# A change to a kernel

A Trainium2 kernel in raw Bass. Each change is traced through the code before it is run; then its result is given, and at the end why.

## The inputs

The reference program's inputs, by name, type and shape:

~~~text
x: float32 [8, 256, 256]
ctx_768: float32 [8, 120, 192]
L0_xattn_W_proj: float32 [192, 256]
L0_xattn_b_proj: float32 [256]
L0_xattn_g_state: float32 [256]
L0_xattn_beta_state: float32 [256]
L0_xattn_g_input: float32 [256]
L0_xattn_beta_input: float32 [256]
L0_xattn_g_out: float32 [256]
L0_xattn_beta_out: float32 [256]
L0_xattn_W_u: float32 [512, 256]
L0_xattn_b_u: float32 [256]
L0_xattn_W_r: float32 [512, 256]
L0_xattn_b_r: float32 [256]
L0_xattn_W_n: float32 [512, 256]
L0_xattn_b_n: float32 [256]
L1_xattn_ln1_g: float32 [256]
L1_xattn_ln1_b: float32 [256]
L1_xattn_a1_Wq: float32 [256, 1024]
L1_xattn_a1_Wk: float32 [256, 1024]
L1_xattn_a1_Wv: float32 [256, 1024]
L1_xattn_a1_Wo: float32 [1024, 256]
L1_xattn_a1_bo: float32 [256]
L1_xattn_ln2_g: float32 [256]
L1_xattn_ln2_b: float32 [256]
L1_xattn_a2_Wq: float32 [256, 1024]
L1_xattn_a2_Wk: float32 [192, 1024]
L1_xattn_a2_Wv: float32 [192, 1024]
L1_xattn_a2_Wo: float32 [1024, 256]
L1_xattn_a2_bo: float32 [256]
L1_xattn_ln3_g: float32 [256]
L1_xattn_ln3_b: float32 [256]
L1_xattn_ff_Wp: float32 [256, 2048]
L1_xattn_ff_bp: float32 [2048]
L1_xattn_ff_Wo: float32 [1024, 256]
L1_xattn_ff_bo: float32 [256]
~~~

## The kernel

This version passes the check below. Parts that the changes do not touch are left out, as marked.

~~~python
from collections import namedtuple
from contextlib import ExitStack
import concourse.bass as bass
from concourse import mybir
F32 = mybir.dt.float32
F32R = mybir.dt.float32r
ALU = mybir.AluOpType
ACT = mybir.ActivationFunctionType
AX = mybir.AxisListType
B, S, D = 8, 256, 256
SC, DC = 120, 192
HEADS, DH = 16, 64
PAIRS = HEADS // 2
FF = 1024
KT = D // 128
NT = S // 128
# ... lines 17 to 22 left out
VW = 2 * DH
DEEP = 4
# ... lines 25 to 34 left out
KTILES = {"L0_xattn_W_proj": 2, "L0_xattn_W_r": 4, "L0_xattn_W_u": 4, "L0_xattn_W_n": 4,
          "L1_xattn_a1_Wq": 2, "L1_xattn_a1_Wk": 2, "L1_xattn_a1_Wv": 2, "L1_xattn_a1_Wo": PAIRS,
          "L1_xattn_a2_Wq": 2, "L1_xattn_a2_Wk": 2, "L1_xattn_a2_Wv": 2, "L1_xattn_a2_Wo": PAIRS,
          "L1_xattn_ff_Wp": 2, "L1_xattn_ff_Wo": FF // 128}
NCOL = {w: D if w.startswith("L0") or w.endswith("Wo") else 2 * FF if w.endswith("Wp") else HEADS * DH for w in KTILES}
# ... lines 40 to 70 left out
STEPS = 2 * B * PAIRS
def phase_of(b):
    return (A1, A2, FFN)[b // B]
def products_until(b, g):
    if b < B:
        return PAIRS * b + g + 1
    return PAIRS * B + 6 * (b - B) + (2, 2, 3, 3, 5, 5, 6, 6)[g]
def key_product(b, c):
    return PAIRS * B + 6 * (b - B) + (1, 4)[c]
def query_product(b, c):
    return PAIRS * B + 6 * (b - B) + (2, 3, 5, 6)[c]
# ... lines 82 to 87 left out
def build(nc, x, ctx_p, weights, params, rows, ident_in, x1_dram, x2_dram, x3_dram, out):
    es = ExitStack()
    with es:
        def sb(name, shape, dt=F32, where=es):
            return where.enter_context(nc.sbuf_tensor(name, shape, dt))
        def sem(name):
            return es.enter_context(nc.semaphore(name))
# ... lines 95 to 160 left out
        with ExitStack() as l1:
# ... lines 162 to 168 left out
            ones = sb("ones", [128, S], where=l1)
            qkh = sb("qkT_hi", [128, PAIRS, 2, S], F32R, where=l1)
            qkl = sb("qkT_lo", [128, PAIRS, 2, S], F32R, where=l1)
            vv = sb("v_hi_lo", [128, NT, HEADS * VW], F32R, where=l1)
            p = sb("p", [128, 2, 2, NT * S], where=l1)
            pTh = sb("pT_hi", [128, 2, 2, NT * S], F32R, where=l1)
            pTl = sb("pT_lo", [128, 2, 2, NT * S], F32R, where=l1)
            rT = sb("rsumT", [128, DEEP, S], where=l1)
            of = sb("oT", [128, DEEP, S], where=l1)
            ob = sb("oT_low_values", [128, 2, S], where=l1)
            on = sb("oT_scaled", [128, S], where=l1)
            oh = sb("oT_hi", [128, PAIRS, S], F32R, where=l1)
            ol = sb("oT_lo", [128, PAIRS, S], F32R, where=l1)
# ... lines 182 to 184 left out
            xo = sb("x_out", [128, NT, D], where=l1)
            xin = sb("x_in", [128, NT, D], where=l1)
            xhat = sb("xhat", [128, NT, D], where=l1)
            hf = xhat
            hh = sb("hT_hi", [128, 2, KT, S], F32R, where=l1)
            hl = sb("hT_lo", [128, 2, KT, S], F32R, where=l1)
            mv1 = sb("mean_var_h", [128, NT, 2], where=l1)
            st61 = sb("bn6_h", [128, NT, 6], where=l1)
            rstd1 = sb("rstd_h", [128, NT], where=l1)
            kdh = qkh[:, :, 1, 0:2 * SC]
            kdl = qkl[:, :, 1, 0:2 * SC]
            gl = p[:, 0, 0, :].rearrange("p (a n) -> p a n", a=2)
            fu = p[:, 0, 1, :].rearrange("p (a n) -> p a n", a=2)
            fh = qkh[:, :, 0, :]
            fl = qkl[:, :, 0, :]
        bank = [es.enter_context(nc.psum_tensor(f"bank{i}", [128, 512], F32)) for i in range(8)]
        consts_in = sem("consts_in")
        passed = sem("passed")
        neg_half_ready = sem("neg_half_ready")
# ... lines 204 to 209 stand in the diff
        z = {n: sem("l0_" + n) for n in (
            "x_in0", "x_in1", "c_in0", "c_in1", "rows_in", "xT", "cT", "xT_full", "xT_hi", "xT_split", "cT_hi", "cT_split", "stats",
            "rstd", "xhat", "tokT", "tok", "tokT_hi", "tokT_split", "tok_full", "tok_hi", "tok_split", "scores",
            "negmax", "exp", "pT", "pT_hi", "pT_split", "routed", "rstats", "rrstd", "rhat", "psT", "ps_full",
            "ps_hi", "ps_split", "inT", "in_full", "in_hi", "in_split", "gate_r", "tanh_r", "rps", "rps_hi",
            "rps_split", "gate_u", "tanh_u", "kept", "gate_n", "cand", "new_step", "new", "new_tok", "ostats", "orstd",
            "ohat", "scaled", "out", "stored")}
        y = {n: sem("l1_" + n) for n in (
            "in", "xb", "stats", "rstd", "xhat", "hT", "h_full", "h_hi", "h_split", "out", "stored", "c_in", "cT",
            "cT_hi", "cT_lo", "qk", "qk_hi", "qk_lo", "v", "v_hi", "v_lo", "scores", "negmax", "exp", "rsum",
            "rsum_row0", "rsum_row1", "rT0", "rT1", "pT", "pT_hi", "pT_lo", "o", "o_low", "o_sum", "o_norm", "o_hi", "o_lo", "wo", "up", "gelu", "glu",
            "f_hi", "f_lo", "down")}
        NI = B // L0B
        LAST = NI - 1
        sums_dram = nc.dram_tensor("rsums_dram", (DEEP, 2, S), F32, kind="Internal").ap()
        def spread_until(G):
            return y[f"rT{G % 2}"], 32 * (G // 2 + 1)
        def out_banks(it):
            return (6, 7) if it == LAST else (1, 3)
# ... lines 229 to 246 left out
        def weights_hi(act, n):
            act.wait_ge(staged[n % STAGES], staged_until(n))
            src, dst = stage[:, n % STAGES, :].rearrange("p (a n) -> p a n", a=2), unit_of(WH, n)
            if UNITS[n].scaled:
                nc.scalar.mul(dst, src, DH ** -0.5).then_inc(w_hi_ready, 1)
            else:
                nc.scalar.copy(dst, src).then_inc(w_hi_ready, 1)
        def weights_lo(dve, n):
            dve.wait_ge(staged[n % STAGES], staged_until(n))
            dve.wait_ge(w_hi_ready, n + 1)
            src, dst, hi = stage[:, n % STAGES, :].rearrange("p (a n) -> p a n", a=2), unit_of(WL, n), unit_of(WH, n).bitcast(F32)
            if UNITS[n].scaled:
                nc.vector.scalar_tensor_tensor(out=dst, in0=src, scalar=DH ** -0.5, in1=hi,
                                               op0=ALU.mult, op1=ALU.subtract).then_inc(w_ready, 1)
            else:
                nc.vector.tensor_tensor(dst, src, hi, ALU.subtract).then_inc(w_ready, 1)
        def v_bank(b, c):
            if b == 0 and c in (0, 2):
                return bank[(4, 0, 3)[c]]
            return bank[7 if b < B or c == 0 else 3]
        def v_rows(b):
# ... lines 268 to 274 stand in the diff
        def first_c():
            return bank[4][:, :].rearrange("p (k n) -> p k n", k=KT)[:, :, 0:L0B * SC]
        def first_tokT():
            return bank[4][:, :].rearrange("p (k n) -> p k n", k=KT)[:, :, 0:L0B * SC]
        def c_bank(b):
            return bank[4 if b == B else 3]
        def c_hi(b):
            return (ch, ch2)[b % 2]
        def c_lo(b):
            return (cl, cl2)[b % 2]
        def c_src(b):
            return c_bank(b)[:, :].rearrange("p (k n) -> p k n", k=KT)[:, :, 0:SC]
        def k_bank(b, c):
            return bank[3 if c == 1 or b == B else 7]
        def k_src(b, c, e):
            return k_bank(b, c)[e * DH:(e + 1) * DH, 0:4 * SC].rearrange("p (g n) -> p g n", g=4)
        def k_dst(buf, c, e):
            return buf[e * DH:(e + 1) * DH, 4 * c:4 * c + 4, e * SC:(e + 1) * SC]
        def q_bank(b, c):
            return bank[7 if c == 0 and b == B else 3]
        def q_src(b, c):
            return q_bank(b, c)[:, :].rearrange("p (g n) -> p g n", g=2)
        def qk_bank(b, g):
            return bank[(2, 2, 5)[g] if b == 0 and g < 3 else 3]
        def qk_src(b, g):
            return qk_bank(b, g)[:, :].rearrange("p (a n) -> p a n", a=2)
# ... lines 301 to 307 stand in the diff
            if G < STEPS // 2:
                return score_bank(G, e)[:, t * S:(t + 1) * S]
            return score_bank(G, e)[:, t * S + e * SC:t * S + (e + 1) * SC]
        def cols_of(G):
            return S if G < STEPS // 2 else SC
        def apart(engine):
            engine.sem_inc(passed, 1)
        block = es.enter_context(nc.Block())
        @block.sync
        def _(sp):
            for a in (z, y):
                sp.sem_inc(a["stored"], 16)
            def batches(dram, first, n):
                return dram[bass.ds(first, n), :, :].rearrange("b (t p) d -> p (b t) d", p=128)
            def load_x(it):
                if it >= 2:
                    sp.wait_ge(z["xT"], it - 1)
                    sp.wait_ge(z["xhat"], it - 1)
                sp.dma_start(x0[:, it % 2, :, :], batches(x, it * L0B, L0B)).then_inc(z[f"x_in{it % 2}"], 16)
# ... lines 327 to 358 left out
                    sp.wait_ge(y["stored"], 16 * (b - B + 2))
                sp.dma_start(xin[:, :, :], batches(source[b // B], b % B, 1)).then_inc(y["in"], 16)
            def load_context(b):
                if b > B:
                    sp.wait_ge(y["cT"], b - B)
                csrc = ctx_p[bass.ds(b - B, 1), :, :].rearrange("b s d -> (b s) d")
                sp.dma_start(cin[:, 0:DC], csrc[:, 0:DC]).then_inc(y["c_in"], 16)
                sp.dma_start(cin[:, DC:D], csrc[:, 128:DC]).then_inc(y["c_in"], 16)
            def store(b):
                sp.wait_ge(y["out"], b + 1)
                sp.dma_start(batches(result[b // B], b % B, 1), xo[:, :, :]).then_inc(y["stored"], 16)
            def send_sums(G):
                sp.wait_ge(y["rsum"], G + 1)
                if G >= DEEP:
                    sp.wait_ge(*spread_until(G - DEEP))
                sp.dma_start(sums_dram[G % DEEP, :, :].rearrange("e (q t) -> q e t", t=NT),
                             rs[:, G % 2, :].rearrange("q (e t) -> q e t", e=2)).then_inc(y[f"rsum_row{G % 2}"], 16)
            def spread_sums(G):
                sp.wait_ge(y[f"rsum_row{G % 2}"], 16 * (G // 2 + 1))
# ... lines 378 to 384 stand in the diff
            store_first(0)
            sp.wait_ge(z["stored"], 16 * 2)
            load(0)
            sp.wait_ge(z["xhat"], NI)
            sp.wait_ge(z["xT"], NI)
            load_context(B)
            store_first(1)
            load(1)
            store_first(2)
            for G in range(STEPS):
                b, i = divmod(G, PAIRS)
                send_sums(G)
                if G >= 1:
                    spread_sums(G - 1)
                if G == 1:
                    store_first(LAST)
                if G == 3:
                    sp.wait_ge(z["stored"], 16 * (NI + 1))
                if i == 3 and b >= 1:
# ... lines 404 to 416 left out
            spread_sums(STEPS - 1)
# ... lines 418 to 424 left out
        def _(pool):
            nc.gpsimd.memset(neg_half[:, :], -0.5).then_inc(neg_half_ready, 1)
            pool.wait_ge(neg_half_ready, 1)
            def scale_and_shift(inv, var, shift, nm, stats, done, it):
# ... lines 429 to 431 left out
                nc.gpsimd.tensor_tensor(shift[:, :], nm[:, :], inv[:, :], ALU.mult).then_inc(done, 1)
# ... lines 433 to 440 left out
            def gain_out(it):
# ... lines 442 to 444 left out
                for t in range(L0T):
                    last = nc.gpsimd.tensor_tensor(x1o[:, t, :], x1o[:, t, :], row("L0_xattn_g_out"), ALU.mult)
# ... lines 447 to 461 left out
                    out_scale(it - 1)
                if front:
                    if it + 1 == LAST:
                        inverse_std(0)
                    routed_scale(it + 1)
                if it == LAST:
                    add_bias(0)
                if it >= 1:
                    gain_out(it - 1)
            def inverse_std(b):
                pool.wait_ge(y["stats"], (b + 1) * 3 * NT)
                nc.gpsimd.tensor_tensor(rstd1[:, :], mv1[:, :, 1], neg_half[:, 0:NT], ALU.pow
                                        ).then_inc(y["rstd"], 1)
            def add_bias(b):
                pool.wait_ge(y["in"], (b + 1) * 16)
                if b >= 2:
                    pool.wait_ge(y["out"], b - 1)
                nc.gpsimd.tensor_tensor(xb[:, b % 2, :, :], xin[:, :, :],
                                        row(phase_of(b).bias).unsqueeze(1).broadcast_to([128, NT, D]),
# ... lines 481 to 498 stand in the diff
                for n, k_ in enumerate((kdh, kdl)):
                    nc.gpsimd.memset(k_[0:DH, 4 * c:4 * c + 4, SC:2 * SC].bitcast(F32), 0.0).then_inc(zeros_step, 1)
                    pool.wait_ge(zeros_step, 4 * c + 2 * n + 1)
                    nc.gpsimd.memset(k_[DH:128, 4 * c:4 * c + 4, 0:SC].bitcast(F32), 0.0).then_inc(zeros_step, 1)
                    pool.wait_ge(zeros_step, 4 * c + 2 * n + 2)
                pool.sem_inc(zeros_ready, 1)
            def step(G):
                b, i = divmod(G, PAIRS)
                if b == B - 1 and i == 4:
# ... lines 508 to 519 stand in the diff
            state_scale(0)
            full_xT(0)
            routed_scale(0)
            for it in range(NI):
                first_layer(it)
            first_constants()
            out_scale(LAST)
            step(0)
            gain_out(LAST)
            for G in range(1, STEPS):
# ... lines 530 to 535 stand in the diff
                    add_bias(b + 1)
        @block.scalar
        def _(act):
            act.wait_ge(consts_in, 16 * 2)
            iu = KT * PCOLS.index("L0_xattn_b_u")
            nc.scalar.mul(half_b[:, :], pp[:, iu:iu + 2 * KT], 0.5).then_inc(half_b_ready, 1)
            act.wait_ge(half_b_ready, 1)
            def hi_xT(it):
                act.wait_ge(z["xT"], it + 1)
                if it >= 1:
                    act.wait_ge(z["xT_full"], it)
                for kt in range(KT):
                    nc.scalar.copy(xTh[:, kt, :], bank[(5, 0)[kt]][:, :]).then_inc(z["xT_hi"], 1)
            def hi_context(it):
                act.wait_ge(z["cT"], it + 1)
                nc.scalar.copy(cTh[:, :, :], first_c()).then_inc(z["cT_hi"], 1)
            def hi_tokensT(it):
                act.wait_ge(z["tokT"], it + 1)
                for m in range(KT):
# ... lines 555 to 673 left out
            def round_pT(G):
                if cols_of(G) == S:
                    for e in range(2):
                        act.wait_ge(y["pT"], 2 * G + e + 1)
                        nc.scalar.copy(pTh[:, G % 2, e, :], bank[4 + e][:, :]).then_inc(y["pT_hi"], 1)
                else:
                    act.wait_ge(y["pT"], 2 * G + 2)
                    nc.scalar.copy(pTh[0:SC, G % 2, :, 0:S], pT_both(G)).then_inc(y["pT_hi"], 2)
            def copy_low_values(G):
                act.wait_ge(y["o"], G + 1)
                if G >= 2:
                    act.wait_ge(y["o_sum"], G - 1)
                nc.scalar.copy(ob[0:DH, G % 2, :], o_bank(G)[DH:128, 0:S])
                nc.scalar.copy(ob[DH:128, G % 2, :], o_bank(G)[0:DH, S:2 * S]).then_inc(y["o_low"], 1)
# ... lines 688 to 701 left out
            def step_self(G):
                b, i = divmod(G, PAIRS)
# ... lines 704 to 715 left out
                if G >= 1:
                    copy_low_values(G - 1)
# ... lines 718 to 722 left out
                    round_self(b, i + 3)
                elif not turn:
                    round_self(b + 1, i - 5)
                elif i == 5:
                    round_keys(B, 0)
                elif i == 6:
                    round_queries(B, 1)
                if b == 0 and i in (0, 2, 4):
                    weights_hi(act, 9 + i // 2)
                if turn and i <= 2:
                    weights_hi(act, 12 + i)
                if turn and i >= 5:
                    weights_hi(act, 10 + i)
                if turn and i == 7:
                    round_context(B + 1)
            def step_cross(G):
                b, i = divmod(G, PAIRS)
                more = b + 1 < 2 * B
                if i == 5 and more:
# ... lines 742 to 748 stand in the diff
                if i == 3:
                    prepare(b + 1)
                if i == 0:
                    round_keys(b, 1)
                if i in (1, 2):
                    round_queries(b, i + 1)
                if i == 3:
                    round_values(b, 1)
                if i in (5, 6) and more:
                    round_queries(b + 1, i - 5)
                if b == B and i in (3, 4):
                    act.wait_ge(y["wo"], B)
                    weights_hi(act, 15 + i)
                if not more and i >= 3:
                    weights_hi(act, 17 + i)
                if i == 7 and b + 2 < 2 * B:
                    round_context(b + 2)
            def feed_forward(b):
                it = b - 2 * B
                for j in range(FF // 128):
                    act.wait_ge(y["up"], it * 8 + j + 1)
                    if 8 * it + j >= 2:
                        act.wait_ge(y["glu"], it * 8 + j - 1)
                    nc.scalar.activation(gl[:, j % 2, :], bank[j % 4][:, S:2 * S], ACT.Gelu,
                                         bias=pp[:, NPC - 8 + j:NPC - 7 + j]).then_inc(y["gelu"], 1)
# ... lines 774 to 780 stand in the diff
                    prepare(b + 1)
            def round_f(it, j):
                act.wait_ge(y["glu"], it * 8 + j + 1)
                if it >= 1:
                    act.wait_ge(y["down"], 8 * (it - 1) + j + 1)
                nc.scalar.copy(fh[:, j, :], fu[:, j % 2, :]).then_inc(y["f_hi"], 1)
            weights_hi(act, 0)
            hi_context(0)
            hi_xT(0)
            normalise_state(0)
            hi_tokensT(0)
            weights_hi(act, 1)
            state_gains(0)
            exp_first(0)
            hi_tokens(0)
            hi_pT(0)
            hi_context(1)
            weights_hi(act, 2)
            normalise_routed(0)
# ... lines 800 to 810 left out
            for G in range(1, STEPS // 2):
                step_self(G)
            for G in range(STEPS // 2, STEPS):
# ... lines 814 to 817 left out
        def _(dve):
# ... lines 819 to 829 left out
            def normalise(dst, src, stat, inv, n, done):
                for t in range(n):
                    nc.vector.tensor_scalar(dst(t), src(t), stat[:, t, 0:1], inv[:, t:t + 1],
                                            ALU.subtract, ALU.mult).then_inc(done, 1)
# ... lines 834 to 846 left out
            def state_stats(it):
# ... lines 848 to 851 left out
                nc.vector.tensor_scalar(negmx[:, :], mvx[:, :, 0], -1.0, None, ALU.mult)
# ... lines 853 to 882 left out
            def max_first(it):
# ... lines 884 to 887 left out
                nc.vector.tensor_scalar(nms0[:, :], nm0[:, :], D ** -0.5, None, ALU.mult).then_inc(z["negmax"], 1)
# ... lines 889 to 904 left out
            def routed_stats(it):
                nonlocal steps
                dve.wait_ge(z["exp"], it + 1)
                nc.vector.scalar_tensor_tensor(out=e2[:, :], in0=sum0[:, :], scalar=EPS, in1=sum0[:, :],
                                               op0=ALU.mult, op1=ALU.mult)
# ... lines 910 to 913 left out
                nc.vector.tensor_scalar(negm2[:, :], mv2[:, :, 0], -1.0, None, ALU.mult)
                nc.vector.tensor_tensor(ve2[:, :], mv2[:, :, 1], e2[:, :], ALU.add).then_inc(z["rstats"], 1)
            def out_stats(it):
# ... lines 917 to 920 left out
                nc.vector.tensor_scalar(negm[:, :], mv[:, :, 0], -1.0, None, ALU.mult)
                nc.vector.tensor_scalar(ve[:, :], mv[:, :, 1], 4.0 * EPS, None, ALU.add).then_inc(z["ostats"], 1)
            def reset_product(it):
                for m in range(KT):
                    dve.wait_ge(z["tanh_r"], it * KT + m + 1)
                    nc.vector.scalar_tensor_tensor(out=tr[:, m, :], in0=tr[:, m, :], scalar=1.0, in1=psf[:, m, :],
                                                   op0=ALU.add, op1=ALU.mult).then_inc(z["rps"], 1)
            def lo_reset(it):
                for m in range(KT):
                    dve.wait_ge(z["rps_hi"], it * KT + m + 1)
                    nc.vector.scalar_tensor_tensor(out=rpl[:, m, :], in0=tr[:, m, :], scalar=0.5,
                                                   in1=rph[:, m, :].bitcast(F32), op0=ALU.mult,
                                                   op1=ALU.subtract).then_inc(z["rps_split"], 1)
            def kept_state(it):
                dve.wait_ge(z["xT_full"], it + 1)
                for m in range(KT):
                    dve.wait_ge(z["tanh_u"], it * KT + m + 1)
                    last = nc.vector.scalar_tensor_tensor(out=keep[:, m, :], in0=tu[:, m, :], scalar=-1.0,
                                                          in1=xTf[:, it % 2, m, :], op0=ALU.add, op1=ALU.mult)
                last.then_inc(z["kept"], 1)
            def new_state(it):
                nonlocal steps
                dve.wait_ge(z["kept"], it + 1)
                for m in range(KT):
                    dve.wait_ge(z["cand"], it * KT + m + 1)
                    nc.vector.scalar_tensor_tensor(out=cand[:, m, :], in0=tu[:, m, :], scalar=1.0, in1=cand[:, m, :],
                                                   op0=ALU.add, op1=ALU.mult).then_inc(z["new_step"], 1)
# ... lines 948 to 996 left out
            def prepare_full(b, bk):
                dve.wait_ge(y["hT"], b + 1)
                for kt in range(KT):
                    nc.vector.tensor_scalar(hf[:, kt, :], bank[bk][:, kt * S:(kt + 1) * S],
                                            pcol(phase_of(b).gamma, kt), pcol(phase_of(b).beta, kt), ALU.mult, ALU.add
# ... lines 1002 to 1029 left out
                                     expsum[:, G % 2, :, :].rearrange("p t e -> p e t")
                                     ).then_inc(y["rsum"], 1)
            def pT_low(G):
                if cols_of(G) == S:
                    for e in range(2):
                        dve.wait_ge(y["pT_hi"], 2 * G + e + 1)
                        nc.vector.tensor_tensor(pTl[:, G % 2, e, :], bank[4 + e][:, :],
                                                pTh[:, G % 2, e, :].bitcast(F32),
                                                ALU.subtract).then_inc(y["pT_lo"], 1)
                else:
                    dve.wait_ge(y["pT_hi"], 2 * G + 2)
                    nc.vector.tensor_tensor(pTl[0:SC, G % 2, :, 0:S], pT_both(G),
                                            pTh[0:SC, G % 2, :, 0:S].bitcast(F32),
                                            ALU.subtract).then_inc(y["pT_lo"], 2)
            def add_low_values(G):
                dve.wait_ge(y["o_low"], G + 1)
                if G >= DEEP:
                    dve.wait_ge(y["o_norm"], G - DEEP + 1)
                nc.vector.tensor_tensor(of[0:DH, G % DEEP, :], o_bank(G)[0:DH, 0:S], ob[0:DH, G % 2, :],
# ... lines 1049 to 1054 stand in the diff
                if b == 0:
                    dve.wait_ge(z["stored"], 16 * (NI + 1))
                if b < 2 * B:
                    dve.wait_ge(y["wo"], b + 1)
                else:
                    dve.wait_ge(y["down"], 8 * (b - 2 * B + 1))
                for t in range(NT):
                    acc = bank[7][:, t * D:(t + 1) * D] if b < 2 * B else bank[7 - t][:, 0:D]
                    last = nc.vector.tensor_tensor(xo[:, t, :], acc, xb[:, b % 2, t, :], ALU.add)
                last.then_inc(y["out"], 1)
            def self_low(b, g):
                dve.wait_ge(y["qk_hi"], products_until(b, g))
                nc.vector.tensor_tensor(qkl[:, g, :, :], qk_src(b, g), qkh[:, g, :, :].bitcast(F32),
                                        ALU.subtract).then_inc(y["qk_lo"], 1)
            def keys_low(b, c):
                dve.wait_ge(y["qk_hi"], key_product(b, c))
                for e in range(2):
                    last = nc.vector.tensor_tensor(k_dst(kdl, c, e), k_src(b, c, e), k_dst(kdh, c, e).bitcast(F32),
                                                   ALU.subtract)
# ... lines 1074 to 1083 left out
            def step_self(G):
                b, i = divmod(G, PAIRS)
# ... lines 1086 to 1103 left out
                if G >= 1:
                    add_low_values(G - 1)
# ... lines 1106 to 1114 left out
                elif not turn:
                    self_low(b + 1, i - 5)
                elif i == 5:
                    keys_low(B, 0)
                elif i == 6:
                    queries_low(B, 1)
                if b == 0 and i in (0, 2, 4):
                    weights_lo(dve, 9 + i // 2)
                if turn and i <= 2:
                    weights_lo(dve, 12 + i)
                if turn and i >= 5:
                    weights_lo(dve, 10 + i)
                if turn and i == 7:
                    context_low(B + 1)
            def step_cross(G):
                b, i = divmod(G, PAIRS)
                more = b + 1 < 2 * B
                inverse_sums(G)
                if G + 1 < STEPS:
                    row_max(G + 1)
                if i == 2:
                    residual(b - 1)
                if i == 3:
                    prepare_full(b + 1, 7)
                if i == 5 and more:
# ... lines 1140 to 1146 stand in the diff
                if i == 1:
                    prepare_xhat(b + 1)
                if i == 4:
                    prepare_lo(b + 1)
                if i == 0:
                    keys_low(b, 1)
                if i in (1, 2):
                    queries_low(b, i + 1)
                if i == 3:
                    values_low(b, 1)
                if i in (5, 6) and more:
                    queries_low(b + 1, i - 5)
                if b == B and i in (3, 4):
                    weights_lo(dve, 15 + i)
                if not more and i >= 3:
                    weights_lo(dve, 17 + i)
                if i == 7 and b + 2 < 2 * B:
                    context_low(b + 2)
            def f_low(it, j):
                dve.wait_ge(y["f_hi"], it * 8 + j + 1)
                nc.vector.tensor_tensor(fl[:, j, :], fu[:, j % 2, :], fh[:, j, :].bitcast(F32),
                                        ALU.subtract).then_inc(y["f_lo"], 1)
            def feed_forward(b):
                it = b - 2 * B
                for j in range(FF // 128):
                    dve.wait_ge(y["gelu"], it * 8 + j + 1)
                    if 8 * it + j >= 2:
                        dve.wait_ge(y["f_lo"], it * 8 + j - 1)
                    nc.vector.scalar_tensor_tensor(out=fu[:, j % 2, :], in0=bank[j % 4][:, 0:S],
                                                   scalar=pp[:, NPC - 16 + j:NPC - 15 + j], in1=gl[:, j % 2, :],
# ... lines 1177 to 1185 stand in the diff
                        if j == 3:
                            prepare_stats(b + 1)
                        if j == 4:
                            prepare_xhat(b + 1)
                        if j == 7:
                            prepare_full(b + 1, 4)
                f_low(it, FF // 128 - 1)
                if b + 1 < 3 * B:
                    prepare_lo(b + 1)
                residual(b)
            state_stats(0)
            weights_lo(dve, 0)
            lo_context(0)
            lo_xT(0)
            lo_tokensT(0)
            weights_lo(dve, 1)
            max_first(0)
            lo_state(0)
            full_tokens(0)
# ... lines 1205 to 1219 left out
            for G in range(STEPS // 2):
                step_self(G)
            for G in range(STEPS // 2, STEPS):
# ... lines 1223 to 1226 left out
        def _(pe):
            def product(dst, terms):
                n = len(terms)
                for i, ((lh, ll), (rh, rl)) in enumerate(terms):
                    nc.tensor.matmul(dst, lh, rh, start=(i == 0), stop=False)
                    nc.tensor.matmul(dst, lh, rl, start=False, stop=False)
                    last = nc.tensor.matmul(dst, ll, rh, start=False, stop=(i == n - 1))
                return last
# ... lines 1235 to 1269 left out
            def first_tokens(it):
                pe.wait_ge(z["tokT_split"], it + 1)
                for c in range(L0B):
                    cc = slice(c * SC, (c + 1) * SC)
# ... lines 1274 to 1277 left out
            def first_scores(it):
# ... lines 1279 to 1282 left out
                for t in range(L0T):
                    tt, cc = slice(t * 128, (t + 1) * 128), slice(t // NT * SC, (t // NT + 1) * SC)
                    last = product(bank[2][:, t * 128:t * 128 + SC],
# ... lines 1286 to 1293 left out
            def first_routed(it):
# ... lines 1295 to 1301 left out
                for t in range(L0T):
                    tt = slice(t * 128, (t + 1) * 128)
                    last = product(bank[(1, 3)[t // 2]][:, t % 2 * D:(t % 2 + 1) * D],
# ... lines 1305 to 1423 left out
            def scores(G):
                b, g = divmod(G, PAIRS)
# ... lines 1426 to 1428 left out
                if 1 <= G < STEPS // 2:
                    pe.wait_ge(y["exp"], 2 * G - 1)
                if G >= STEPS // 2:
                    pe.wait_ge(y["exp"], max(STEPS, 2 * G - 2))
# ... lines 1433 to 1435 left out
                for t in range(NT):
                    tt = slice(t * 128, (t + 1) * 128)
                    if b < B:
                        for n, (lhs, rhs) in enumerate(((qkh, qkh), (qkh, qkl), (qkl, qkh))):
                            for e in range(2):
                                pr = slice(e * DH, (e + 1) * DH)
# ... lines 1442 to 1444 left out
                    else:
                        last = product(score_bank(G, 0)[:, t * S:t * S + 2 * SC],
                                       [((qkh[:, g, 0, tt], qkl[:, g, 0, tt]), (kdh[:, g, :], kdl[:, g, :]))])
                last.then_inc(y["scores"], 1)
            def transpose_p(G):
# ... lines 1450 to 1457 left out
                            pe.wait_ge(y["pT_lo"], 2 * G + e - 1)
                        for t in range(NT):
                            for j in range(NT):
                                last = nc.tensor.transpose(bank[4 + e][:, j * S + t * 128:j * S + (t + 1) * 128],
                                                           p[:, G % 2, e, t * S + j * 128:t * S + (j + 1) * 128],
                                                           ident[:, :])
                        last.then_inc(y["pT"], 1)
                else:
                    pe.wait_ge(y["pT_lo"], 2 * G - 1 if G == STEPS // 2 else 2 * G - 2)
                    for e in range(2):
                        pe.wait_ge(y["exp"], 2 * G + e + 1)
                        for t in range(NT):
                            last = nc.tensor.transpose(pT_both(G)[:, e, t * 128:(t + 1) * 128],
                                                       p[:, G % 2, e, t * SC:(t + 1) * SC], ident[:, :])
                    last.then_inc(y["pT"], 2)
            def weighted_values(G):
                b, g = divmod(G, PAIRS)
                cols = cols_of(G)
                r, tiles = min(cols, 128), NT if cols == S else 1
# ... lines 1477 to 1485 stand in the diff
                        vs = vv[0:r, j, (2 * g + e) * VW:(2 * g + e + 1) * VW]
                        pc = slice(j * S, (j + 1) * S)
                        nc.tensor.matmul(dst, vs, pTh[0:r, G % 2, e, pc], start=(j == 0), stop=False)
                        last = nc.tensor.matmul(dst, vs, pTl[0:r, G % 2, e, pc], start=False, stop=(j == tiles - 1))
                last.then_inc(y["o"], 1)
            def project_out(b, first, last_g):
                if first == 0:
                    if b == 2 * B - 1:
                        pe.wait_ge(y["h_full"], KT * (b + 2))
                    else:
                        pe.wait_ge(y["v_lo"], values_until(b + 1, 0))
                    if b % B == 0:
                        pe.wait_ge(w_ready, 12 if b == 0 else 20)
                for g in range(first, last_g):
                    pe.wait_ge(y["o_lo"], b * PAIRS + g + 1)
                    for t in range(NT):
                        tt = slice(t * 128, (t + 1) * 128)
                        wh, wl = wcols(phase_of(b).wo, g, 0, D)
                        dst = bank[7][:, t * D:(t + 1) * D]
                        nc.tensor.matmul(dst, oh[:, g, tt], wh, start=(g == 0 and t == 0), stop=False)
                        nc.tensor.matmul(dst, oh[:, g, tt], wl, start=False, stop=False)
                        last = nc.tensor.matmul(dst, ol[:, g, tt], wh, start=False,
                                                stop=(g == PAIRS - 1 and t == NT - 1))
                if last_g == PAIRS:
# ... lines 1510 to 1512 left out
            def project_self(b, g):
# ... lines 1514 to 1516 left out
                elif b == 0 and g == 2:
                    pe.wait_ge(z["tanh_u"], KT * NI)
                elif b == 0 and g == 3:
                    pe.wait_ge(y["v_lo"], value_product(0, 2))
                else:
                    pe.wait_ge(y["qk_lo"], PAIRS * b + g)
                h = hidden(b)
                for i, w in enumerate((A1W + "q", A1W + "k")):
                    last = product(qk_bank(b, g)[:, i * S:(i + 1) * S],
                                   [(wcols(w, kt, g * 128, 128), h[kt]) for kt in range(KT)])
                last.then_inc(y["qk"], 1)
            def project_values(b, c):
                if b == 0 and c == 0:
                    pe.wait_ge(y["cT_lo"], 1)
                elif b == 0 and c == 2:
# ... lines 1532 to 1534 left out
                if b < B:
# ... lines 1536 to 1539 left out
                    tt = slice(c // 2 * 128, (c // 2 + 1) * 128)
# ... lines 1541 to 1549 left out
                if b < B:
                    last = product(dst, list(zip(left, w)))
# ... lines 1552 to 1565 left out
            def project_queries(b, c):
# ... lines 1567 to 1574 left out
                for g in range(2):
                    last = product(q_bank(b, c)[:, g * S:(g + 1) * S],
                                   [(wcols(A2W + "q", kt, (2 * c + g) * 128, 128), h[kt]) for kt in range(KT)])
                last.then_inc(y["qk"], 1)
            def step_self(G):
                b, i = divmod(G, PAIRS)
# ... lines 1581 to 1587 left out
                elif not turn:
                    project_self(b + 1, i - 5)
                elif i == 5:
                    project_keys(B, 0)
                elif i == 6:
# ... lines 1593 to 1616 left out
            def step_cross(G):
                b, i = divmod(G, PAIRS)
                more = b + 1 < 2 * B
                if G + 1 < STEPS:
# ... lines 1621 to 1635 left out
                if i == 2:
                    pe.wait_ge(y["out"], b)
                    prepare(b + 1, 7)
                if i == 4 and more:
                    pe.wait_ge(y["h_full"], KT * (b + 2))
                    project_keys(b + 1, 0)
                if i == 7 and b + 2 < 2 * B:
                    context(b + 2)
                if i == 5 and more:
                    project_values(b + 1, 0)
                if i == 6:
                    project_out(b, 0, 2)
                if i == 7:
                    project_out(b, 2, 5)
            def feed_forward(b):
                it = b - 2 * B
                pe.wait_ge(y["h_split"], b + 1)
                if it == 0:
                    pe.wait_ge(w_ready, 24)
                for j in range(FF // 128):
                    if 8 * it + j >= 4:
                        pe.wait_ge(y["glu"], it * 8 + j - 3)
                    elif j == 2:
                        pe.wait_ge(y["o_sum"], STEPS - 1)
                    for i in range(2):
                        last = product(bank[j % 4][:, i * S:(i + 1) * S],
                                       [(wcols("L1_xattn_ff_Wp", kt, i * FF + j * 128, 128), hidden(b)[kt])
                                        for kt in range(KT)])
                    last.then_inc(y["up"], 1)
                    if it == 0 and j == 1:
                        weighted_values(STEPS - 1)
                    if j == 3:
                        if it == 0:
                            project_out(b - 1, 5, 8)
                            pe.wait_ge(w_ready, 26)
                        pe.wait_ge(y["out"], b)
                    if j >= 4:
                        down(it, j - 4)
                    if j == 6 and b + 1 < 3 * B:
                        prepare(b + 1, 4)
                for j in range(4, FF // 128):
                    down(it, j)
            def down(it, j):
                pe.wait_ge(y["f_lo"], it * 8 + j + 1)
                for t in range(NT):
                    tt = slice(t * 128, (t + 1) * 128)
# ... lines 1682 to 1712 left out
            for G in range(STEPS // 2):
                step_self(G)
            for G in range(STEPS // 2, STEPS):
# ... lines 1716 to 1718 left out
def kernel(**inputs):
# ... lines 1720 to 1725 left out
    def tiles(w):
        k, n = w.shape
        kt = -(-k // 128)
        padded = _np.zeros((kt * 128, n), f32)
        padded[:k] = w
        return padded.reshape(kt, 128, n).transpose(1, 0, 2).reshape(128, kt * n)
    chunks = []
    for ws, n in zip(WSETS, WCHUNKS):
# ... lines 1734 to 1738 left out
        chunks.append(packed.reshape(128, n, CH).transpose(1, 0, 2))
# ... lines 1740 to 1756 left out
~~~

## The check

Each version is built for the chip and then run in the instruction-level simulator with its race detector on. The run must end, and the outputs must be finite and agree with the reference within bounds. A version can fail by a data race, a semaphore race, a deadlock, NaN or inf, wrong values, a read of memory that it has not written, or a refusal by the build. The simulator fills memory that was never written with NaN and refuses most reads of bytes that still belong to an earlier tile.

## Change 1, to the kernel above

~~~diff
--- before.py
+++ after.py
@@ -204,6 +204,7 @@
         half_b_ready = sem("half_b_ready")
         zeros_ready = sem("zeros_ready")
         zeros_step = sem("zeros_step")
+        v_zeros_ready = sem("v_zeros_ready")
         staged = [sem(f"weights_staged{i}") for i in range(STAGES)]
         w_hi_ready = sem("w_hi_ready")
         w_ready = sem("w_ready")
@@ -268,7 +269,11 @@
             return 128 if b < B else SC
         def v_src(b, c):
             return v_bank(b, c)[0:v_rows(b), :].rearrange("p (g e d) -> p g e d", g=4, e=2)
+        def padded(c):
+            return vv[0:SC, :, 0:PAIRS * 3 * DH].rearrange("p j (g s d) -> p j g s d", g=PAIRS, s=3)[:, :, 4 * c:4 * c + 4, :, :]
         def v_dst(b, c, low):
+            if b >= B:
+                return padded(c)[:, int(low), :, 0:3:2, :]
             part = vv[0:v_rows(b), c // 2, c % 2 * 4 * 2 * VW:(c % 2 + 1) * 4 * 2 * VW]
             part = part.rearrange("p (g s d) -> p g s d", g=4, s=4)
             return part[:, :, 1:3, :] if low else part[:, :, 0:4:3, :]
@@ -301,7 +306,7 @@
         def score_bank(G, e):
             return bank[(2 * G + e) % 3 if G < STEPS // 2 else G % 2]
         def o_bank(G):
-            return bank[6 if G < STEPS // 2 or G % 2 else 2]
+            return bank[6] if G < STEPS // 2 else bank[6 if G % 2 else 2][:, 0:S]
         def pT_both(G):
             return bank[4 + G % 2][0:SC, :].rearrange("p (e n) -> p e n", e=2)
         def scores_at(G, e, t):
@@ -378,7 +383,7 @@
                 if G >= 2:
                     sp.wait_ge(*spread_until(G - 2))
                 if G >= DEEP:
-                    sp.wait_ge(y["o_norm"], G - DEEP + 1)
+                    sp.wait_ge(y["o_norm" if G - DEEP < STEPS // 2 else "o_sum"], G - DEEP + 1)
                 for e in range(2):
                     sp.dma_start(rT[e * DH:(e + 1) * DH, G % DEEP, :],
                                  sums_dram[G % DEEP, e:e + 1, :].partition_broadcast(DH)).then_inc(y[f"rT{G % 2}"], 16)
@@ -481,18 +486,27 @@
                                         ALU.add).then_inc(y["xb"], 1)
             def split_o(G):
                 pool.wait_ge(y["o_sum"], G + 1)
-                pool.wait_ge(*spread_until(G))
                 if G >= 1:
                     pool.wait_ge(y["o_lo"], G)
-                nc.gpsimd.tensor_tensor(on[:, :].rearrange("p (t q) -> p t q", t=NT),
-                                        of[:, G % DEEP, :].rearrange("p (t q) -> p t q", t=NT),
-                                        rT[:, G % DEEP, :].rearrange("p (q t) -> p t q", t=NT),
-                                        ALU.mult).then_inc(y["o_norm"], 1)
-                pool.wait_ge(y["o_norm"], G + 1)
-                nc.gpsimd.tensor_tensor(oh[:, G % PAIRS, :], on[:, :], ones[:, :], ALU.mult).then_inc(y["o_hi"], 1)
+                if G < STEPS // 2:
+                    pool.wait_ge(*spread_until(G))
+                    nc.gpsimd.tensor_tensor(on[:, :].rearrange("p (t q) -> p t q", t=NT),
+                                            of[:, G % DEEP, :].rearrange("p (t q) -> p t q", t=NT),
+                                            rT[:, G % DEEP, :].rearrange("p (q t) -> p t q", t=NT),
+                                            ALU.mult).then_inc(y["o_norm"], 1)
+                    pool.wait_ge(y["o_norm"], G + 1)
+                    full = on[:, :]
+                else:
+                    full = of[:, G % DEEP, :]
+                nc.gpsimd.tensor_tensor(oh[:, G % PAIRS, :], full, ones[:, :], ALU.mult).then_inc(y["o_hi"], 1)
                 pool.wait_ge(y["o_hi"], G + 1)
-                nc.gpsimd.tensor_tensor(ol[:, G % PAIRS, :], on[:, :], oh[:, G % PAIRS, :].bitcast(F32),
+                nc.gpsimd.tensor_tensor(ol[:, G % PAIRS, :], full, oh[:, G % PAIRS, :].bitcast(F32),
                                         ALU.subtract).then_inc(y["o_lo"], 1)
+            def zero_values(c, read):
+                pool.wait_ge(y["o"], read)
+                pool.wait_ge(y["o_lo"], read - 1)
+                nc.gpsimd.memset(padded(c)[:, :, :, 1, :].bitcast(F32), 0.0).then_inc(v_zeros_ready, 1)
+                pool.wait_ge(v_zeros_ready, c + 1)
             def zero_keys(c, read):
                 pool.wait_ge(y["scores"], read)
                 pool.wait_ge(y["o_lo"], read - 1)
@@ -508,12 +522,18 @@
                     zero_keys(0, G)
                 if b == B and i == 0:
                     zero_keys(1, G)
+                if b == B - 1 and i == 5:
+                    zero_values(0, G - 1)
+                if b == B and i == 1:
+                    zero_values(1, G - 1)
                 if i == 0:
                     inverse_std(b + 1)
                 if i == 3:
                     add_bias(b + 1)
-                if G >= 1:
+                if 1 <= G <= STEPS // 2:
                     split_o(G - 1)
+                if G >= STEPS // 2 + 2:
+                    split_o(G - 2)
             def first_constants():
                 nc.gpsimd.memset(ones[:, :], 1.0).then_inc(neg_half_ready, 1)
                 pool.wait_ge(neg_half_ready, 2)
@@ -530,6 +550,7 @@
                 step(G)
             for b in range(2 * B, 3 * B):
                 if b == 2 * B:
+                    split_o(STEPS - 2)
                     split_o(STEPS - 1)
                 if b + 1 < 3 * B:
                     inverse_std(b + 1)
@@ -742,7 +763,8 @@
                     round_keys(b + 1, 0)
                 if i == 6 and more:
                     round_values(b + 1, 0)
-                copy_low_values(G - 1)
+                if G == STEPS // 2:
+                    copy_low_values(G - 1)
                 round_pT(G)
                 if G + 1 < STEPS:
                     softmax_pair(G + 1)
@@ -774,7 +796,6 @@
                     if j >= 1:
                         round_f(it, j - 1)
                     if j == 1 and it == 0:
-                        copy_low_values(STEPS - 1)
                         weights_hi(act, 25)
                 round_f(it, FF // 128 - 1)
                 if b + 1 < 3 * B:
@@ -1049,6 +1070,14 @@
                                         ALU.add)
                 nc.vector.tensor_tensor(of[DH:128, G % DEEP, :], o_bank(G)[DH:128, S:2 * S], ob[DH:128, G % 2, :],
                                         ALU.add).then_inc(y["o_sum"], 1)
+            def normalise_o(G):
+                dve.wait_ge(y["o"], G + 1)
+                dve.wait_ge(*spread_until(G))
+                dve.wait_ge(y["o_norm" if G - DEEP < STEPS // 2 else "o_lo"], G - DEEP + 1)
+                nc.vector.tensor_tensor(of[:, G % DEEP, :].rearrange("p (t q) -> p t q", t=NT),
+                                        o_bank(G).rearrange("p (t q) -> p t q", t=NT),
+                                        rT[:, G % DEEP, :].rearrange("p (q t) -> p t q", t=NT),
+                                        ALU.mult).then_inc(y["o_sum"], 1)
             def residual(b):
                 dve.wait_ge(y["xb"], b + 1)
                 dve.wait_ge(y["stored"], 16 * (b + 1))
@@ -1140,7 +1169,10 @@
                     keys_low(b + 1, 0)
                 if i == 6 and more:
                     values_low(b + 1, 0)
-                add_low_values(G - 1)
+                if G == STEPS // 2:
+                    add_low_values(G - 1)
+                if G >= STEPS // 2 + 2:
+                    normalise_o(G - 2)
                 pT_low(G)
                 if i == 0:
                     prepare_stats(b + 1)
@@ -1177,9 +1209,12 @@
                                                    op0=ALU.add, op1=ALU.mult).then_inc(y["glu"], 1)
                     if j >= 1:
                         f_low(it, j - 1)
+                    if it == 0 and j == 0:
+                        normalise_o(STEPS - 2)
                     if it == 0 and j == 1:
-                        add_low_values(STEPS - 1)
                         weights_lo(dve, 25)
+                    if it == 0 and j == 2:
+                        normalise_o(STEPS - 1)
                     if it == 0 and j == 3:
                         residual(b - 1)
                     if b + 1 < 3 * B:
@@ -1477,9 +1512,18 @@
                 if G == 0:
                     pe.wait_ge(z["ohat"], NI)
                 if G >= 1:
-                    pe.wait_ge(y["o_sum"], G if G < STEPS // 2 else G - 1)
+                    pe.wait_ge(y["o_sum"], G if G < STEPS // 2 else max(STEPS // 2, G - 1))
                 pe.wait_ge(y["pT_lo"], 2 * G + 2)
                 pe.wait_ge(y["v_lo"], values_until(b, g))
+                if b >= B:
+                    if b == B and g in (0, 4):
+                        pe.wait_ge(v_zeros_ready, 1 + g // 4)
+                    terms = []
+                    for e in range(2):
+                        vc = slice(g * 3 * DH + e * DH, g * 3 * DH + e * DH + 128)
+                        terms.append(((vv[0:SC, 0, vc], vv[0:SC, 1, vc]), (pTh[0:SC, G % 2, e, 0:S], pTl[0:SC, G % 2, e, 0:S])))
+                    product(o_bank(G), terms).then_inc(y["o"], 1)
+                    return
                 for e in range(2):
                     dst = o_bank(G)[:, e * S:(e + 1) * S]
                     for j in range(tiles):
~~~

### Trace

1. Hunks in order.
- New semaphore `v_zeros_ready`.
- `padded(c)`: a view of `vv[0:120, 2, 0:1536]` as 8 pairs × 3 slots × 64. `v_dst` for b >= 8 uses slots 0 and 2, with hi at j=0 and lo at j=1.
- `o_bank`: for G >= 64 returns a 256-column slice of bank 2 (even G) or 6 (odd G).
- `spread_sums`: the rT reuse wait becomes `o_sum` once G-4 >= 64.
- Pool `split_o`: for G >= 64 the multiply goes and `of` is read directly. `zero_values` is new. Cross calls lag by two, with an extra `split_o(STEPS - 2)` in the tail.
- ACT: `copy_low_values` is kept only at G=64 (for 63), and the call in the feed-forward is removed.
- DVE: `normalise_o` is new, called as `normalise_o(G - 2)` and at feed-forward j=0 and j=2. `add_low_values` is kept only at G=64.
- PE `weighted_values`: the wait becomes `max(STEPS // 2, G-1)`, and a cross branch issues one `product`.

2. Layout and arithmetic. `v_src` is [120,4,2,64], and `padded(c)[:, low, :, 0:3:2, :]` is also [120,4,2,64].
- For pair g the columns are [v0 | zero | v1] from 192g. With e=0, `vc` = 192g..+128 gives v0 on output rows 0..63 and zeros on 64..127. With e=1, `vc` starts at 192g+64 and gives zeros, then v1.
- The six matmuls accumulate into one [128,256] group, with `start` only on the first and `stop` on the last. Slot 7 ends at 1536, below 2048.
- The moving operand `pTh[0:SC, G % 2, e, 0:S]` is exactly what `round_pT` writes in cross. Only the lo·lo term is lost, which is tiny. Values agree.

3. Are the zeros written before the read, and is the old data dead by then? Self pairs take 256 columns each.
- `zero_values(0, G-1)` at G=61 waits `o` >= 60, so products 0..59 are done. Columns 64..703 belong to pairs 0..2 of batch 7 (G=56..58), which are finished.
- `zero_values(1, G-1)` at G=65 waits `o` >= 64. Columns 832..1471 are pairs 3..5 of batch 7, also finished.
- PE waits `v_zeros_ready` 1 at G=64 and 2 at G=68, and later value writes touch slots 0 and 2 only. Every byte of the 120 rows read has a writer.
- The memset view is [120,2,4,64] on SBUF through `.bitcast(F32)`, the form `zero_keys` uses on its F32R buffers.

4. Do the value writes now hit live `vv`? For c=0, columns 0..767 are written at both j, against 0..1023 at j=0 before. A weighted product of a pair reads both j, so completion of pairs 0..3 frees both.
- For c=1, columns 768..1535 hold pairs 3..5 of batch 7, or cross pairs 4..7 of the previous batch.
- Between cross batches, `project_values(b + 1, 0)` sits in PE step i=5. `weighted_values(127)` stands in the feed-forward, so step G carries `weighted_values(G-1)`, and pair 3 of b is issued in step i=4. The Trainium skill's TensorE page says matmuls complete in program order, so `v` follows the read. The exact line of `project_values(b, 1)` is left out; ACT rounds it at i=3, and the last reader of b-1 is issued at i=0.

5. Removing `copy_low_values(G-1)` removes ACT's wait on `o`. What else leaned on it?
- `pTh[G%2]` is rewritten by `round_pT(G)`, after `weighted_values(G-2)` read it. `round_pT` waits `pT` >= 2G+2, raised by `transpose_p(G)`. `weighted_values(G-2)` is in PE step G-1, and by its use the transpose stands in step G (that line is left out). In-order PE completion orders it. `pTl` follows through `pT_hi`.
- `expsum[(G+1)%2]` is rewritten by the exponentials of G+1, which depend on `row_max(G + 1)`. DVE issues that after `inverse_sums(G)`, so the read by `inverse_sums(G-1)` is earlier.
- `o_low` stops at 64, and its only printed waiter is `add_low_values`, called up to 63.

6. `o_norm` stops at 64. `spread_sums` for G=64..67 waits 61..64, all reachable. From G=68 it waits `o_sum` >= 65, raised by `normalise_o(64)`, the actual reader of that rT slot. `normalise_o` for 64..67 waits `o_norm` 61..64 before overwriting `of`. From 68 it waits `o_lo` >= G-3, which follows both pool reads in `split_o(G-4)`.

7. PSUM reuse.
- G=64 writes bank 2. The last self scores there are from G=62, and `scores(64)` already waited `exp` >= 128.
- G=65 writes bank 6 after `o_sum` >= 64, hence after `add_low_values(63)` and the ACT copies before it.
- G=66 needs 65, so `normalise_o(64)` has read bank 2. G=127 needs 126, so bank 6 is free of 125.
- Feed-forward j=2 writes bank 2 after `o_sum` >= 127, which is `normalise_o(126)`. `down` reaches bank 6 only after `out` >= 16, which follows `normalise_o(127)` and `residual(15)` on DVE.

8. Does the lag deadlock? DVE step 66 runs `normalise_o(64)` with `o` >= 65 from PE step 65. That PE step waits `pT_lo` 130 from DVE step 64 and `o_sum` 64, also from step 64. A middle trip G=100 needs `weighted_values(98)` (PE step 99), rT 98 (SP step 99) and `o_lo` >= 95 (Pool step 96). All are behind.
- At G=127, `normalise_o(125)` allows PE's j=1 product. DVE j=0 gives 127, PE up j=2 proceeds, DVE j=2 gives 128, and Pool's tail gives `o_lo` 128 for `project_out(b - 1, 5, 8)` at j=3.
- Pool calls: 0..63 by step 64, then 64..125 in steps 66..127, then 126 and 127. None is missing or doubled.

9. Does `project_out` outrun the lag? At i=7, pair 4 needs `split_o(8b+4)` (Pool step i=6), fed by DVE step i=6. This closes. For pairs 5..7, the cross call is among the left-out lines. Pair 7 is normalised in DVE step 8b+1, and DVE's `residual(b-1)` stands in step 8b+2. A call at i=1 or i=2 works, because `scores(G+1)` opens the PE step and feeds `row_max`. A call at i=0 would close a cycle; that line is unseen. The later `pe.wait_ge(y["out"], b)` at i=2 fits a call at i=1 or early i=2.

10. Reuse of `oh` has no explicit wait. `split_o(G)` follows `o_sum`, which follows `o` of G, issued on PE after the previous batch's projection of that slot. The chain survives with `normalise_o` waiting on `o`.

11. Operands: `normalise_o` reads one PSUM input and one SBUF input on DVE, which the PSUM page allows. Pool reads only SBUF `of`. rT row order (e × 64 rows, `(q t)`) is the one the old pool multiply used, and `o_bank` columns are (t q). Legal and consistent.

12. Weighing: no printed line yields a race, a stale read or a wrong value. The riskiest access is the rewrite of `pTh[G%2]` without the ACT wait on `o`, closed by `act.wait_ge(y["pT"], 2 * G + 2)` with PE order. What remains is the unseen placement of the late `project_out`, where a hang would be the failure. The forecast is a pass.

Verdict before the run: it passes the check (chance of passing: 85 in 100).

### Result

The version passed the check. It also gave the right result on a Trainium2 chip.

## Why change 1 passed

A near version failed with a data race:

~~~text
PsumBankConflict: PSUM bank conflict (core 0): DVE READ(bank6) and the earlier PE WRITE(bank6) both use PSUM bank 6, partitions 0-31, and nothing orders them: the earlier instruction is PE instruction #4089 and engine DVE is only synchronized with PE instructions through #4083.
Prior Instruction I-13333 :  PE Matmult out=[dt.float32@bank6_set+256:[[512, 128], [1, 256]]] in=[dt.float32r@pT_hi_set+1536:[[2048, 120], [1, 256]], dt.float32r@v_hi_lo_set+2304:[[4096, 120], [1, 128]]] start_tensor_calc=False stop_tensor_calc=True tile_size=(128, 128) tile_position=(0, 0)  update:S[l1_o]++1
[cut]
~~~

From that version to this one:

~~~diff
--- before.py
+++ after.py
@@ -307,5 +307,5 @@
             return bank[(2 * G + e) % 3 if G < STEPS // 2 else G % 2]
         def o_bank(G):
-            return bank[6] if G < STEPS // 2 else bank[6][:, G % 2 * S:(G % 2 + 1) * S]
+            return bank[6] if G < STEPS // 2 else bank[6 if G % 2 else 2][:, 0:S]
         def pT_both(G):
             return bank[4 + G % 2][0:SC, :].rearrange("p (e n) -> p e n", e=2)
@@ -1700,4 +1700,6 @@
                     if 8 * it + j >= 4:
                         pe.wait_ge(y["glu"], it * 8 + j - 3)
+                    elif j == 2:
+                        pe.wait_ge(y["o_sum"], STEPS - 1)
                     for i in range(2):
                         last = product(bank[j % 4][:, i * S:(i + 1) * S],
~~~

The place most easily broken is the overlap of product G on PE with `normalise_o(G-1)` on DVE. The product waits only for `o_sum` at `max(STEPS // 2, G-1)`, so from G=65 `normalise_o(G-1)` may still be reading. `bank[6 if G % 2 else 2][:, 0:S]` keeps the two in different banks. The next product in the same bank, G+1, waits for `o_sum` >= G, which `normalise_o(G-1)` raises.

The near version put both results into halves of bank 6. Its message names the earlier PE write: columns from 256, `pT_hi` offset 1536 (odd step, e=1), `v_hi_lo` offset 2304 (j=1, column 256, so pair 1), raising `l1_o`. It is the sixth and last matmul of a product. DVE is ordered only through #4083, six earlier than #4089; if the product's six matmuls are numbered in a row, DVE is ordered with none of them. The DVE read is likely the `normalise_o` of the product before; the message does not give its columns.

The rule, from the message and the Trainium skill's PSUM page: two engines may not use one bank and partition quadrant unordered, even at disjoint columns.

Using bank 2 needs one more guard: `pe.wait_ge(y["o_sum"], STEPS - 1)` makes up j=2 wait for `normalise_o(126)`. Dropping it alone was not run.

The trace in hindsight. Step 7 decided it: it follows the reuse of banks 2 and 6, with G=66 needing `o_sum` 65 and up j=2 needing 127.

Two wordings are false. Step 1: "`copy_low_values` is kept only at G=64", and the same of `add_low_values`; `step_self` still calls both for G-1. Step 11: "Pool reads only SBUF `of`"; the cross branch also reads `ones` and `oh`, both SBUF.

Step 12 names the `pTh` rewrite as riskiest, but the near run broke at the bank choice.

Steps 4, 5, 9 and 10 rest partly on left-out PE lines. The pass settles that the unseen `project_out` placement does not hang, and that the inferred orders hold in this version.

To carry over. When a change moves double-buffered matmul results inside PSUM, check that the result being written and the one another engine may still be reading lie in different banks, not merely different columns. Then check the wait of the next user of each bank.
